# A change to a kernel

A Trainium2 kernel in Tile for eight cores. Each change is traced through the code before it is run; then its result is given, and at the end why.

## The inputs

From the reference program:

~~~python
kernel_name = 'mk_adj_resnorm_d2_adj_r2_9432c3'
~~~

The reference program's inputs, by name, type and shape, before any split over the cores:

~~~text
x: bfloat16 [5120, 64]
adj: bfloat16 [5120, 5120]
L0_gnn_W_u: bfloat16 [64, 64]
L0_gnn_diag_u: bfloat16 [2048]
L0_gnn_par_u: bfloat16 [2]
L0_gnn_W_i: bfloat16 [64, 64]
L0_gnn_diag_i: bfloat16 [3072]
L0_gnn_par_i: bfloat16 [2]
L0_gnn_ln_gamma: bfloat16 [64]
L0_gnn_ln_beta: bfloat16 [64]
L1_gnn_W: bfloat16 [64, 64]
L1_gnn_b: bfloat16 [64]
~~~

## The kernel

This version passes the check below. Lines that stand in the diff are not repeated here, as marked.

~~~python
from concourse import bass, mybir
BF = mybir.dt.bfloat16
# ... lines 3 to 8 stand in the diff
EPS = 1e-5
PIECES = ((0, 1), (2, 3), (4,))
G1 = 384
def input_shard_spec():
    return {"x": (SHARD, None), "adj": (None, SHARD)}
def cols(ap, a):
    return ap[:, a:512:4] if a < 4 else ap[:, 512:640]
def kernel(tc, ins, outs):
    nc = tc.nc
    V, S, T, P, Y = nc.vector, nc.scalar, nc.tensor, nc.gpsimd, nc.sync
    out = outs[0]
    adj = ins["adj"]
    with (
        tc.sbuf_pool(name="big", bufs=1) as big,
        tc.sbuf_pool(name="work", bufs=1) as wk,
        tc.psum_pool(name="ps", bufs=1) as ps,
    ):
        A = big.tile([128, 40, 640], BF, name="A")
        AT = big.tile([128, 5, 40, 128], BF, name="AT")
        eall = big.tile([128, 8, 5 * 65], BF, name="eall")
        recv = [big.tile([128, 8, len(pc) * 64], BF, name=f"recv{i}") for i, pc in enumerate(PIECES)]
        zall = [big.tile([128, 8, len(pc) * 64], BF, name=f"zall{i}") for i, pc in enumerate(PIECES)]
# ... lines 31 to 58 stand in the diff
                out=A[:, 5 * g : 5 * g + 4, lo:hi],
# ... lines 60 to 139 stand in the diff
            pt = bank(7, [128, 400], F32, "pt")
# ... lines 141 to 156 stand in the diff
            def pass1(cs, k):
                for a in range(5):
                    for c in cs:
                        T.matmul(
                            pt[:, 65 * c : 65 * c + 65], lhsT=A[:, 5 * k + a, 128 * c : 128 * c + 128],
                            rhs=eall[:, k, 65 * a : 65 * a + 65],
                            start=first[0], stop=(k == 7 and a == 4), skip_group_check=True,
                        )
# ... lines 165 to 230 stand in the diff
            ptv = pt[:, 0:325].rearrange("p (c f) -> p c f", f=65)
            V.tensor_copy(t[:, 0:3, :], ptv[:, 0:3, 0:64])
            ph = [bank(a, [128, 8, 64], F32, f"ph{a}") for a in range(5)]
            opened = set()
            def pass2(a, k, cs, last):
                for c in cs:
                    T.matmul(ph[a][:, k, :], lhsT=AT[:, c, 5 * k + a, :], rhs=t[:, c, :],
                             start=(a not in opened), stop=(last and c == cs[-1]), skip_group_check=True)
# ... lines 239 to 246 stand in the diff
                    pass2(a, k, C1, False)
            pass1(C2, 7)
# ... lines 249 to 255 stand in the diff
                for ai, a in enumerate(pc):
                    for k in range(8):
                        pass2(a, k, C2, True)
                    if a % 2 == 0:
                        S.copy(hs[:, :, ai, :], ph[a][:])
                    else:
                        V.tensor_copy(hs[:, :, ai, :], ph[a][:])
                inc = cc.remote_dma_broadcast_einops(
# ... lines 264 to 278 stand in the diff
            dinv = wk.tile([128, 5], F32, name="dinv")
            V.tensor_scalar(dinv[:], degl[:], 1e-30, None, ALU.max)
# ... lines 281 to 310 stand in the diff
                V.reciprocal(rs1, rs1)
                V.tensor_tensor(m, m, rs1, ALU.mult)
                V.scalar_tensor_tensor(m, sm[:, 3, :], 2.0, m, ALU.mult, ALU.add)
# ... lines 314 to 385 stand in the diff
~~~

## The check

Each version is built for the chip and then run in the instruction-level simulator with its race detector on. The run must end, and the outputs must be finite and agree with the reference within bounds. A version can fail by a data race, a semaphore race, a deadlock, NaN or inf, wrong values, a read of memory that it has not written, or a refusal by the build. The simulator fills memory that was never written with NaN and refuses most reads of bytes that still belong to an earlier tile. Tile gives a tile its slot at its first write; tiles of one tag take their slots in the order in which the code first writes them, while other ready work may be reordered; a deadlock over slots is found when the kernel is built.

## Change 1, to the kernel above

~~~diff
--- before.py
+++ after.py
@@ -3,6 +3,7 @@
 F32 = mybir.dt.float32
 ALU = mybir.AluOpType
 ACTF = mybir.ActivationFunctionType
+ENG = mybir.EngineType
 AX = mybir.AxisListType
 SHARD = ("core_a", "core_b", "hbm")
 GROUPS = [list(range(8))]
@@ -31,28 +32,13 @@
         gath = big.tile([128, 8, 320], BF, name="gath")
         def bank(n, shape, dt, name):
             return ps.tile(shape, dt, name=name, tag=f"b{n}")
-        du, di = ins["L0_gnn_diag_u"], ins["L0_gnn_diag_i"]
-        dTu = wk.tile([4, 640], BF, name="dTu")
-        dTi = wk.tile([5, 640], BF, name="dTi")
-        V.memset(dTu[:, 128:640], 0.0)
-        V.memset(dTi[:, 0:128], 0.0)
         xb = wk.tile([128, 5, 64], BF, name="xb")
-        wst = wk.tile([128, 64], BF, name="wst")
+        d40 = wk.tile([40, 128], BF, name="d40")
+        wui = wk.tile([128, 2, 64], BF, name="wui")
         par = wk.tile([128, 4], BF, name="par")
         gd = wk.tile([128, 2, 128], BF, name="gd")
         bb = wk.tile([128, 64], BF, name="bb")
         w1 = wk.tile([128, 128], BF, name="w1")
-        P.memset(w1[:], 0.0)
-        Y.dma_start(out=xb[:, 0:4, :], in_=ins["x"][0:512, :].rearrange("(p a) f -> p a f", a=4))
-        S.dma_start(out=dTi[1:5, :], in_=di[512:3072].rearrange("(b p) -> b p", p=640))
-        Y.dma_start(out=xb[:, 4, :], in_=ins["x"][512:640, :])
-        S.dma_start(out=dTi[0:1, 128:640], in_=di[0:512].unsqueeze(0))
-        Y.dma_start(out=wst[0:64, :], in_=ins["L0_gnn_W_u"][:, :])
-        S.dma_start(out=dTu[3:4, 0:128], in_=du[1920:2048].unsqueeze(0))
-        S.dma_start(out=dTu[0:3, :], in_=du[0:1920].rearrange("(b p) -> b p", p=640))
-        Y.dma_start(out=wst[64:128, :], in_=ins["L0_gnn_W_i"][:, :])
-        Y.dma_start(out=par[:, 0:2], in_=ins["L0_gnn_par_u"][:].partition_broadcast(128))
-        S.dma_start(out=par[:, 2:4], in_=ins["L0_gnn_par_i"][:].partition_broadcast(128))
         def load(g, lo, hi):
             r0 = 640 * g
             Y.dma_start(
@@ -60,80 +46,102 @@
                 in_=adj[r0 : r0 + 512, lo:hi].rearrange("(p a) c -> p a c", a=4),
             )
             Y.dma_start(out=A[:, 5 * g + 4, lo:hi], in_=adj[r0 + 512 : r0 + 640, lo:hi])
-        for g in range(2):
+        manual = tc.manual_schedule(engines={ENG.PE, ENG.DVE, ENG.Activation, ENG.SP, ENG.Pool})
+        manual.__enter__()
+        Y.dma_start(out=xb[:, 0:4, :], in_=ins["x"][0:512, :].rearrange("(p a) f -> p a f", a=4))
+        S.dma_start(out=d40[0:16, :], in_=ins["L0_gnn_diag_u"][:].rearrange("(r p) -> r p", p=128))
+        Y.dma_start(out=xb[:, 4, :], in_=ins["x"][512:640, :])
+        S.dma_start(out=d40[16:40, :], in_=ins["L0_gnn_diag_i"][:].rearrange("(r p) -> r p", p=128))
+        for g in range(3):
             load(g, 0, G1)
-        S.dma_start(out=w1[0:64, 0:64], in_=ins["L1_gnn_W"][:, :])
-        S.dma_start(out=w1[64:128, 64:128], in_=ins["L1_gnn_W"][:, :])
-        for i, n in enumerate(("L0_gnn_ln_gamma", "L0_gnn_ln_beta")):
-            for r in range(2):
-                S.dma_start(out=gd[:, i, 64 * r : 64 * r + 64], in_=ins[n][:].partition_broadcast(128))
-        S.dma_start(out=bb[:], in_=ins["L1_gnn_b"][:].partition_broadcast(128))
         S.preload_act_table(ACTF.Sqrt)
+        P.memset(w1[:], 0.0)
         idx = wk.tile([128, 136], BF, name="idx")
         P.memset(idx[:], 1.0)
         P.affine_select(idx[:], idx[:], pattern=[[1, 136]], base=-8, channel_multiplier=-1,
                         compare_op=ALU.is_equal, fill=0.0)
         ident = idx[:, 8:136]
-        sel = wk.tile([128, 896], F32, name="sel")
+        for r in range(2):
+            P.dma_start(out=wui[64 * r : 64 * r + 64, 0, :], in_=ins["L0_gnn_W_u"][:, :])
+            P.dma_start(out=wui[64 * r : 64 * r + 64, 1, :], in_=ins["L0_gnn_W_i"][:, :])
+        P.dma_start(out=par[:, 0:2], in_=ins["L0_gnn_par_u"][:].partition_broadcast(128))
+        P.dma_start(out=par[:, 2:4], in_=ins["L0_gnn_par_i"][:].partition_broadcast(128))
+        idd = wk.tile([40, 2, 40], BF, name="idd")
+        P.memset(idd[:], 0.0)
+        P.tensor_copy(idd[0:16, 0, :], ident[0:16, 0:40])
+        P.tensor_tensor(idd[:, 1, :], ident[0:40, 0:40], idd[:, 0, :], ALU.subtract)
+        for r in range(2):
+            P.dma_start(out=w1[64 * r : 64 * r + 64, 64 * r : 64 * r + 64], in_=ins["L1_gnn_W"][:, :])
+        for i, n in enumerate(("L0_gnn_ln_gamma", "L0_gnn_ln_beta")):
+            P.dma_start(out=gd[:, i, 0:64], in_=ins[n][:].partition_broadcast(128))
+        P.dma_start(out=bb[:], in_=ins["L1_gnn_b"][:].partition_broadcast(128))
+        epsc = wk.tile([128, 1], F32, name="epsc")
+        P.memset(epsc[:], EPS)
         cb = wk.tile([128, 128], BF, name="cb")
-        om = wk.tile([128, 2], F32, name="om")
+        om = wk.tile([128, 2], BF, name="om")
         P.memset(cb[:], 0.0)
         P.memset(cb[0:64, 0:64], -1.0 / 64)
         P.memset(cb[64:128, 64:128], -1.0 / 64)
+        P.tensor_tensor(cb[:], cb[:], ident, ALU.add)
         P.memset(om[:], 0.0)
         P.memset(om[0:64, 0:1], 1.0)
         P.memset(om[64:128, 1:2], 1.0)
-        P.tensor_tensor(cb[:], cb[:], ident, ALU.add)
-        epsc = wk.tile([128, 1], F32, name="epsc")
-        P.memset(epsc[:], EPS)
         vpid = nc.vector.partition_id()
+        np_ = len(PIECES)
         with tc.collective(
             replica_groups=GROUPS,
             shared_outs=[eall[:], *[r[:] for r in recv], *[z[:] for z in zall], gath[:]],
-            sems=2 + 2 * len(PIECES),
+            sems=3 + 2 * np_,
         ) as cc:
-            np_ = len(PIECES)
-            sem_e, sem_g, sem_h, sem_z = cc.sems[0], cc.sems[1], cc.sems[2 : 2 + np_], cc.sems[2 + np_ : 2 + 2 * np_]
+            sem_e, sem_g, sem_h, sem_z = cc.sems[0], cc.sems[1:3], cc.sems[3 : 3 + np_], cc.sems[3 + np_ : 3 + 2 * np_]
             xm = wk.tile([128, 5], F32, name="xm")
             V.tensor_reduce(xm[:], xb[:], AX.X, ALU.add)
-            wsum = wk.tile([128, 1], F32, name="wsum")
-            V.tensor_reduce(wsum[:], wst[:], AX.X, ALU.add)
             V.tensor_scalar(xm[:], xm[:], 1.0 / 64, None, ALU.mult)
+            xc = wk.tile([128, 5, 64], F32, name="xc")
+            V.tensor_tensor(xc[:], xb[:], xm[:].unsqueeze(2).to_broadcast([128, 5, 64]), ALU.subtract)
+            eown = wk.tile([128, 5, 65], BF, name="eown")
+            V.memset(eown[:, :, 64:65], 1.0)
+            pxx = bank(2, [128, 3, 128], BF, "pxx")
+            for q in range(3):
+                n = 128 if q < 2 else 64
+                T.transpose(pxx[0:n, q, :], xb[:].rearrange("p a f -> p (a f)")[:, 128 * q : 128 * q + n], ident)
+            xt = wk.tile([128, 3, 128], BF, name="xt")
+            V.tensor_copy(xt[:, 0:2, :], pxx[:, 0:2, :])
+            V.tensor_copy(xt[0:64, 2, :], pxx[0:64, 2, :])
+            wsum = wk.tile([128, 2], F32, name="wsum")
+            V.tensor_reduce(wsum[:], wui[:], AX.X, ALU.add)
             V.tensor_scalar(wsum[:], wsum[:], 1.0 / 64, None, ALU.mult)
+            wc = wk.tile([128, 2, 64], BF, name="wc")
+            V.tensor_tensor(wc[:], wui[:], wsum[:].unsqueeze(2).to_broadcast([128, 2, 64]), ALU.subtract)
+            pd = bank(0, [128, 5, 2, 8], F32, "pd")
+            for a in range(4):
+                for r in range(4):
+                    T.matmul(pd[32 * r : 32 * r + 32, a, :, :], lhsT=d40[:, a::4], rhs=idd[:, :, r:40:5],
+                             start=True, stop=True, tile_position=(0, 32 * r), skip_group_check=True)
+            T.matmul(pd[:, 4, :, :], lhsT=d40[:], rhs=idd[:, :, 4:40:5], start=True, stop=True, skip_group_check=True)
+            py0 = bank(1, [128, 3, 128], F32, "py0")
+            py1 = bank(3, [128, 2, 128], F32, "py1")
+            yw = [py0[:, 0, :], py0[:, 1, :], py0[:, 2, :], py1[:, 0, :], py1[:, 1, :]]
+            for a in range(5):
+                r = 64 * (a % 2)
+                T.matmul(yw[a], lhsT=xt[r : r + 64, a // 2, :], rhs=wc[r : r + 64, :, :].rearrange("p i f -> p (i f)"),
+                         start=True, stop=True, skip_group_check=True)
             pp = wk.tile([128, 2], F32, name="pp")
             V.tensor_tensor(pp[:], par[:, 0:4:2], par[:, 1:4:2], ALU.mult)
-            wc = wk.tile([128, 64], BF, name="wc")
-            V.tensor_scalar(wc[:], wst[:], wsum[:, 0:1], None, ALU.subtract)
-            pd = bank(0, [128, 2, 5, 8], F32, "pd")
-            for a in range(5):
-                T.matmul(pd[:, 0, a, :], lhsT=cols(dTu[:], a), rhs=ident[0:4, 0:8], start=True, stop=True)
-                T.matmul(pd[:, 1, a, :], lhsT=cols(dTi[:], a), rhs=idx[0:5, 5:13], start=True, stop=True)
             dloc = wk.tile([128, 2, 5], F32, name="dloc")
             for i in range(2):
-                V.tensor_scalar(dloc[:, i, :].unsqueeze(2), pd[:, i, :, bass.ds(vpid, 1)], pp[:, i : i + 1], None, ALU.mult)
-            xd = wk.tile([128, 5, 2, 64], BF, name="xd")
-            V.tensor_tensor(xd[:, :, 0, :], xb[:], dloc[:, 0, :].unsqueeze(2).to_broadcast([128, 5, 64]), ALU.mult)
-            V.tensor_tensor(xd[:, :, 1, :], xb[:], dloc[:, 1, :].unsqueeze(2).to_broadcast([128, 5, 64]), ALU.mult)
-            pxt = bank(1, [128, 5, 128], BF, "pxt")
+                V.tensor_scalar(dloc[:, i, :].unsqueeze(2), pd[:, :, i, bass.ds(vpid, 1)], pp[:, i : i + 1], None, ALU.mult)
             for a in range(5):
-                T.transpose(pxt[:, a, :], xd[:, a, :, :].rearrange("p i f -> p (i f)"), ident)
-            xc = wk.tile([128, 5, 64], F32, name="xc")
-            V.tensor_tensor(xc[:], xb[:], xm[:].unsqueeze(2).to_broadcast([128, 5, 64]), ALU.subtract)
-            xdt = wk.tile([128, 5, 128], BF, name="xdt")
-            V.tensor_copy(xdt[:], pxt[:])
-            pe = bank(0, [128, 5, 64], F32, "pe")
+                V.scalar_tensor_tensor(xc[:, a, :], yw[a][:, 0:64], dloc[:, 0, a : a + 1], xc[:, a, :], ALU.mult, ALU.add)
             for a in range(5):
-                T.matmul(pe[:, a, :], lhsT=xdt[:, a, :], rhs=wc[:], start=True, stop=True)
-            eown = wk.tile([128, 5, 65], BF, name="eown")
-            V.memset(eown[:, :, 64:65], 1.0)
-            V.tensor_tensor(eown[:, :, 0:64], pe[:], xc[:], ALU.add)
+                V.scalar_tensor_tensor(eown[:, a, 0:64], yw[a][:, 64:128], dloc[:, 1, a : a + 1], xc[:, a, :], ALU.mult, ALU.add)
             inc = cc.remote_dma_broadcast_einops(
                 eall[:], eown[:].rearrange("p a f -> p (a f)"), remote_sem=sem_e, repeat="R p f -> S p R f"
             )
             cc.wait_inc(sem_e, inc, acquire=[eall[:]])
             gate = wk.tile([1, 64], BF, name="gate")
-            Y.dma_start(out=gate[:], in_=eown[0:1, 0, 0:64])
-            for g in range(2, 8):
+            Y.dma_start(out=gate[:], in_=eown[0:1, 4, 0:64])
+            for g in range(3, 8):
                 load(g, 0, G1)
             for g in range(8):
                 load(g, G1, 640)
@@ -141,16 +149,16 @@
             evac = [0]
             def copy_out(dst, src):
                 evac[0] += 1
-                if evac[0] % 5 in (1, 3):
+                if evac[0] % 2:
+                    V.tensor_copy(dst, src)
+                else:
                     S.copy(dst, src)
-                else:
-                    V.tensor_copy(dst, src)
             rot = [0]
             def transposes(cs, js, banks):
                 tp = bank(banks[rot[0] % len(banks)], [128, len(cs), len(js), 128], BF, "tp")
                 rot[0] += 1
-                for ci, c in enumerate(cs):
-                    for ji, j in enumerate(js):
+                for ji, j in enumerate(js):
+                    for ci, c in enumerate(cs):
                         T.transpose(tp[:, ci, ji, :], A[:, j, 128 * c : 128 * c + 128], ident)
                 copy_out(AT[:, cs[0] : cs[-1] + 1, js[0] : js[-1] + 1, :], tp[:])
             first = [True]
@@ -165,66 +173,62 @@
                         first[0] = False
             C1, C2 = [0, 1, 2], [3, 4]
             LAG = 3
-            allb = [0, 1, 2, 3, 4, 5, 6]
-            def trans1(k):
+            allb = [4, 5, 6, 2, 0, 1, 3]
+            def params():
+                P.tensor_copy(gd[:, :, 64:128], gd[:, :, 0:64])
+                pg = bank(0, [128, 2, 128], BF, "pg")
+                for i in range(2):
+                    T.transpose(pg[:, i, :], gd[:, i, :], ident)
+                gcol = wk.tile([128, 1], F32, name="gcol")
+                V.tensor_copy(gcol[:], pg[:, 0, 0:1])
+                bth = wk.tile([128, 128], BF, name="bth")
+                V.tensor_scalar(bth[:], pg[:, 1, :], 0.5, None, ALU.mult)
+                cb2 = wk.tile([128, 128], BF, name="cb2")
+                P.tensor_scalar(cb2[:], cb[:], 2.0, None, ALU.mult)
+                pcw = bank(1, [128, 128], F32, "pcw")
+                T.matmul(pcw[:], lhsT=cb[:], rhs=w1[:], start=True, stop=True)
+                cw2 = wk.tile([128, 128], BF, name="cw2")
+                V.tensor_scalar(cw2[:], pcw[:], 2.0, None, ALU.mult)
+                r1 = wk.tile([128, 2, 65], BF, name="r1")
+                V.tensor_scalar(r1[:, :, 0:64], pcw[:].rearrange("p (a f) -> p a f", a=2), gcol[:, 0:1], None, ALU.mult)
+                P.tensor_scalar(r1[:, :, 64:65], om[:].unsqueeze(2), gcol[:, 0:1], None, ALU.mult)
+                r2 = wk.tile([128, 2, 2], BF, name="r2")
+                P.tensor_copy(r2[:, :, 0:1], om[:].unsqueeze(2))
+                P.tensor_scalar(r2[:, :, 1:2], om[:].unsqueeze(2), gcol[:, 0:1], gcol[:, 0:1], ALU.mult, ALU.mult)
+                pX = bank(2, [128, 320], F32, "pX")
+                pxc = bank(0, [128, 320], F32, "pxc")
+                pgx = bank(3, [128, 3, 128], F32, "pgx")
+                for q in range(3):
+                    n = 128 if q < 2 else 64
+                    for dst, rhs in ((pX, cw2), (pxc, cb2)):
+                        T.matmul(dst[:, 128 * q : 128 * q + n], lhsT=xt[0:n, q, :], rhs=rhs[0:n, 0:n], start=True, stop=False)
+                        T.matmul(dst[:, 128 * q : 128 * q + n], lhsT=bth[0:n, :], rhs=rhs[0:n, 0:n], start=False, stop=True)
+                    T.matmul(pgx[0:n, q, :], lhsT=cb2[0:n, 0:n], rhs=xt[0:n, q, :], start=True, stop=False)
+                    T.matmul(pgx[0:n, q, :], lhsT=cb2[0:n, 0:n], rhs=bth[0:n, :], start=False, stop=True)
+                X = wk.tile([128, 5, 64], F32, name="X")
+                S.copy(X[:].rearrange("p a f -> p (a f)"), pX[:])
+                x2c = wk.tile([128, 5, 64], F32, name="x2c")
+                S.copy(x2c[:].rearrange("p a f -> p (a f)"), pxc[:])
+                sqx = wk.tile([128, 5, 64], F32, name="sqx")
+                P.tensor_tensor(sqx[:], x2c[:], x2c[:], ALU.mult)
+                gxt = wk.tile([128, 3, 128], F32, name="gxt")
+                V.tensor_scalar(gxt[:, 0:2, :], pgx[:, 0:2, :], gcol[:, 0:1], None, ALU.mult)
+                V.tensor_scalar(gxt[0:64, 2, :], pgx[0:64, 2, :], gcol[0:64, 0:1], None, ALU.mult)
+                s5 = wk.tile([128, 5], F32, name="s5")
+                V.tensor_reduce(s5[:], sqx[:], AX.X, ALU.add)
+                sel = wk.tile([128, 896], BF, name="sel")
+                P.memset(sel[:], 1.0)
+                P.affine_select(sel[:], sel[:], pattern=[[1, 896]], base=-384, channel_multiplier=-1,
+                                compare_op=ALU.is_equal, fill=0.0)
+                return r1, r2, X, x2c, gxt, s5, sel
+            for k in range(8):
                 transposes(C1, [5 * k, 5 * k + 1], allb)
                 transposes(C1, [5 * k + 2, 5 * k + 3], allb)
                 transposes(C1, [5 * k + 4], allb)
-            for k in range(8):
-                trans1(k)
+                if k == 2:
+                    r1, r2, X, x2c, gxt, s5, sel = params()
                 if k >= LAG:
                     pass1(C1, k - LAG)
-                if k == 4:
-                    pg = bank(0, [128, 2, 128], BF, "pg")
-                    for i in range(2):
-                        T.transpose(pg[:, i, :], gd[:, i, :], ident)
-                    gcol = wk.tile([128, 1], F32, name="gcol")
-                    V.tensor_copy(gcol[:], pg[:, 0, 0:1])
-                    bth = wk.tile([128, 128], BF, name="bth")
-                    V.tensor_scalar(bth[:], pg[:, 1, :], 0.5, None, ALU.mult)
-                    pcw = bank(1, [128, 128], F32, "pcw")
-                    T.matmul(pcw[:], lhsT=cb[:], rhs=w1[:], start=True, stop=True)
-                    cw2 = wk.tile([128, 128], BF, name="cw2")
-                    V.tensor_scalar(cw2[:], pcw[:], 2.0, None, ALU.mult)
-                    r1 = wk.tile([128, 2, 65], BF, name="r1")
-                    V.tensor_scalar(r1[:, :, 0:64], pcw[:].rearrange("p (a f) -> p a f", a=2), gcol[:, 0:1], None, ALU.mult)
-                    P.tensor_scalar(r1[:, :, 64:65], om[:].unsqueeze(2), gcol[:, 0:1], None, ALU.mult)
-                    r2 = wk.tile([128, 2, 2], BF, name="r2")
-                    P.tensor_copy(r2[:, :, 0:1], om[:].unsqueeze(2))
-                    P.tensor_scalar(r2[:, :, 1:2], om[:].unsqueeze(2), gcol[:, 0:1], gcol[:, 0:1], ALU.mult, ALU.mult)
-                    cb2 = wk.tile([128, 128], BF, name="cb2")
-                    P.tensor_scalar(cb2[:], cb[:], 2.0, None, ALU.mult)
-                    pxx = bank(2, [128, 3, 128], BF, "pxx")
-                    for q in range(3):
-                        n = 128 if q < 2 else 64
-                        T.transpose(pxx[0:n, q, :], xb[:].rearrange("p a f -> p (a f)")[:, 128 * q : 128 * q + n], ident)
-                    xt = wk.tile([128, 3, 128], BF, name="xt")
-                    V.tensor_copy(xt[:, 0:2, :], pxx[:, 0:2, :])
-                    V.tensor_copy(xt[0:64, 2, :], pxx[0:64, 2, :])
-                    pX = bank(3, [128, 320], F32, "pX")
-                    pxc = bank(4, [128, 320], F32, "pxc")
-                    pgx = bank(5, [128, 3, 128], F32, "pgx")
-                    for q in range(3):
-                        n = 128 if q < 2 else 64
-                        for dst, rhs in ((pX, cw2), (pxc, cb2)):
-                            T.matmul(dst[:, 128 * q : 128 * q + n], lhsT=xt[0:n, q, :], rhs=rhs[0:n, 0:n], start=True, stop=False)
-                            T.matmul(dst[:, 128 * q : 128 * q + n], lhsT=bth[0:n, :], rhs=rhs[0:n, 0:n], start=False, stop=True)
-                        T.matmul(pgx[0:n, q, :], lhsT=cb2[0:n, 0:n], rhs=xt[0:n, q, :], start=True, stop=False)
-                        T.matmul(pgx[0:n, q, :], lhsT=cb2[0:n, 0:n], rhs=bth[0:n, :], start=False, stop=True)
-                    X = wk.tile([128, 5, 64], F32, name="X")
-                    S.copy(X[:].rearrange("p a f -> p (a f)"), pX[:])
-                    x2c = wk.tile([128, 5, 64], F32, name="x2c")
-                    V.tensor_copy(x2c[:].rearrange("p a f -> p (a f)"), pxc[:])
-                    sqx = wk.tile([128, 5, 64], F32, name="sqx")
-                    P.tensor_tensor(sqx[:], x2c[:], x2c[:], ALU.mult)
-                    s5 = wk.tile([128, 5], F32, name="s5")
-                    V.tensor_reduce(s5[:], sqx[:], AX.X, ALU.add)
-                    gxt = wk.tile([128, 3, 128], F32, name="gxt")
-                    V.tensor_scalar(gxt[:, 0:2, :], pgx[:, 0:2, :], gcol[:, 0:1], None, ALU.mult)
-                    V.tensor_scalar(gxt[0:64, 2, :], pgx[0:64, 2, :], gcol[0:64, 0:1], None, ALU.mult)
-                    P.memset(sel[:], 1.0)
-                    P.affine_select(sel[:], sel[:], pattern=[[1, 896]], base=-384, channel_multiplier=-1,
-                                    compare_op=ALU.is_equal, fill=0.0)
             for k in range(8 - LAG, 8):
                 pass1(C1, k)
             t = wk.tile([128, 5, 64], BF, name="t")
@@ -239,8 +243,8 @@
                     opened.add(a)
             rot[0] = 0
             for k in range(8):
-                transposes(C2, [5 * k, 5 * k + 1, 5 * k + 2, 5 * k + 3], [5, 6])
-                transposes(C2, [5 * k + 4], [5, 6])
+                transposes(C2, [5 * k, 5 * k + 1, 5 * k + 2], [5, 6])
+                transposes(C2, [5 * k + 3, 5 * k + 4], [5, 6])
                 if k >= 1:
                     pass1(C2, k - 1)
                 for a in range(5):
@@ -249,7 +253,7 @@
             V.tensor_copy(t[:, 3:5, :], ptv[:, 3:5, 0:64])
             deg = wk.tile([128, 5], F32, name="deg")
             V.tensor_scalar(deg[:].unsqueeze(2), ptv[:, :, 64:65], 1.0, None, ALU.add)
-            hss = []
+            dsp = wk.tile([128, 5, 2], BF, name="dsp")
             for i, pc in enumerate(PIECES):
                 nb = len(pc)
                 hs = wk.tile([128, 8, nb, 64], BF, name=f"hs{i}")
@@ -264,15 +268,16 @@
                     recv[i][:], hs[:].rearrange("p k a f -> p k (a f)"), remote_sem=sem_h[i], rearrange="R p S f -> S p R f"
                 )
                 cc.wait_inc(sem_h[i], inc, acquire=[recv[i][:]])
-                hss.append(hs)
-            pdg = bank(5, [128, 4], F32, "pdg")
+            V.tensor_copy(dsp[:, :, 0], deg[:])
+            V.tensor_tensor(dsp[:, :, 1], deg[:], dsp[:, :, 0], ALU.subtract)
+            pdg = bank(5, [128, 4, 2], F32, "pdg")
             for a in range(4):
                 for c in range(4):
                     o = 384 - 128 * c + a
-                    T.matmul(pdg[:, a : a + 1], lhsT=sel[:, o : o + 509 : 4], rhs=deg[:, c : c + 1],
+                    T.matmul(pdg[:, a, :], lhsT=sel[:, o : o + 509 : 4], rhs=dsp[:, c, :],
                              start=(c == 0), stop=(c == 3), skip_group_check=True)
             degl = wk.tile([128, 5], F32, name="degl")
-            V.tensor_copy(degl[:, 0:4], pdg[:])
+            V.tensor_reduce(degl[:, 0:4], pdg[:], AX.X, ALU.add)
             V.tensor_copy(degl[:, 4:5], deg[:, 4:5])
             pos = wk.tile([128, 5], F32, name="pos")
             V.tensor_scalar(pos[:], degl[:], 0.0, None, ALU.is_gt)
@@ -281,30 +286,32 @@
             S.activation(dinv[:], dinv[:], ACTF.Sqrt)
             V.reciprocal(dinv[:], dinv[:])
             V.tensor_tensor(dinv[:], dinv[:], pos[:], ALU.mult)
-            zs, sts = [], []
-            for i, pc in enumerate(PIECES):
-                nb = len(pc)
-                n = 64 * nb
-                a0 = pc[0]
-                q = a0 // 2
+            L = [dict() for _ in PIECES]
+            def ln_a(i):
+                d, pc = L[i], PIECES[i]
+                n, q = 64 * len(pc), pc[0] // 2
                 pht = bank((6, 5, 6)[i], [128, 128], F32, "pht")
                 for s in range(8):
                     T.matmul(pht[0:n, :], lhsT=recv[i][:, s, :], rhs=ident, start=(s == 0), stop=(s == 7))
-                sq = wk.tile([128, 128], BF, name=f"sq{i}")
-                S.activation(sq[0:n, :], pht[0:n, :], ACTF.Square)
-                htb = wk.tile([128, 128], BF, name=f"htb{i}")
-                V.tensor_copy(htb[0:n, :], pht[0:n, :])
-                hx = wk.tile([128, 128], F32, name=f"hx{i}")
-                V.tensor_tensor(hx[0:n, :], pht[0:n, :], gxt[0:n, q, :], ALU.mult)
+                d["sq"] = wk.tile([128, 128], BF, name=f"sq{i}")
+                d["htb"] = wk.tile([128, 128], BF, name=f"htb{i}")
+                d["hx"] = wk.tile([128, 128], BF, name=f"hx{i}")
+                S.activation(d["sq"][0:n, :], pht[0:n, :], ACTF.Square)
+                V.tensor_copy(d["htb"][0:n, :], pht[0:n, :])
+                V.tensor_tensor(d["hx"][0:n, :], pht[0:n, :], gxt[0:n, q, :], ALU.mult)
+            def ln_b(i):
+                d, pc = L[i], PIECES[i]
+                nb = len(pc)
+                n, a0 = 64 * nb, pc[0]
                 pst = bank((0, 1, 2)[i], [128, 2, 68], F32, "pst")
-                T.matmul(pst[:, 0:nb, 65:67], lhsT=sq[0:n, :], rhs=r2[0:n, 0:nb, :], start=True, stop=True, skip_group_check=True)
-                T.matmul(pst[:, 0:nb, 0:65], lhsT=htb[0:n, :], rhs=r1[0:n, 0:nb, :], start=False, stop=True, skip_group_check=True)
-                T.matmul(pst[:, 0:nb, 67:68], lhsT=hx[0:n, :], rhs=om[0:n, 0:nb].unsqueeze(2), start=False, stop=True, skip_group_check=True)
-                st = wk.tile([128, 6, nb], F32, name=f"st{i}")
-                rs1, rs2, m, nm = st[:, 0, :], st[:, 1, :], st[:, 2, :], st[:, 3, :]
+                T.matmul(pst[:, 0:nb, 65:67], lhsT=d["sq"][0:n, :], rhs=r2[0:n, 0:nb, :], start=True, stop=True, skip_group_check=True)
+                T.matmul(pst[:, 0:nb, 0:65], lhsT=d["htb"][0:n, :], rhs=r1[0:n, 0:nb, :], start=False, stop=True, skip_group_check=True)
+                T.matmul(pst[:, 0:nb, 67:68], lhsT=d["hx"][0:n, :], rhs=om[0:n, 0:nb].unsqueeze(2), start=False, stop=True, skip_group_check=True)
+                st = d["st"] = wk.tile([128, 6, nb], F32, name=f"st{i}")
+                rs1, rs2, m = st[:, 0, :], st[:, 1, :], st[:, 2, :]
                 sv = pst[:, 0:nb, 64:68].rearrange("p a s -> p s a")
                 S.activation(rs1, sv[:, 1, :], ACTF.Sqrt, bias=epsc[:, 0:1], scale=1.0 / 64)
-                sm = wk.tile([128, 4, nb], F32, name=f"sm{i}")
+                sm = d["sm"] = wk.tile([128, 4, nb], F32, name=f"sm{i}")
                 V.tensor_copy(sm[:], sv)
                 V.scalar_tensor_tensor(m, sm[:, 0, :], -1.0 / 64, sm[:, 0, :], ALU.mult, ALU.mult)
                 V.tensor_tensor(m, m, sm[:, 2, :], ALU.add)
@@ -314,72 +321,104 @@
                 V.tensor_tensor(m, m, rs1, ALU.mult)
                 V.tensor_tensor(m, m, s5[:, a0 : a0 + nb], ALU.add)
                 S.activation(rs2, m, ACTF.Sqrt, bias=epsc[:, 0:1], scale=1.0 / 64)
-                yv = wk.tile([128, nb, 64], F32, name=f"yv{i}")
+                yv = d["yv"] = wk.tile([128, nb, 64], F32, name=f"yv{i}")
                 for ai in range(nb):
                     V.scalar_tensor_tensor(yv[:, ai, :], pst[:, ai, 0:64], st[:, 0, ai : ai + 1], X[:, a0 + ai, :],
                                            ALU.mult, ALU.add)
+            def ln_c(i):
+                d, pc = L[i], PIECES[i]
+                nb, a0 = len(pc), pc[0]
+                st = d["st"]
+                rs2, m = st[:, 1, :], st[:, 2, :]
                 V.reciprocal(rs2, rs2)
                 V.tensor_tensor(m, rs2, dinv[:, a0 : a0 + nb], ALU.mult)
-                z = wk.tile([128, nb, 64], BF, name=f"z{i}")
-                V.tensor_tensor(z[:], yv[:], m.unsqueeze(2).to_broadcast([128, nb, 64]), ALU.mult)
+                z = d["z"] = wk.tile([128, nb, 64], BF, name=f"z{i}")
+                V.tensor_tensor(z[:], d["yv"][:], m.unsqueeze(2).to_broadcast([128, nb, 64]), ALU.mult)
                 inc = cc.remote_dma_broadcast_einops(
                     zall[i][:], z[:].rearrange("p a f -> p (a f)"), remote_sem=sem_z[i], repeat="R p f -> S p R f"
                 )
                 cc.wait_inc(sem_z[i], inc, acquire=[zall[i][:]])
-                zs.append(z)
-                sts.append((st, sm))
-            x1s = []
-            for i, pc in enumerate(PIECES):
-                nb = len(pc)
-                a0 = pc[0]
-                st, sm = sts[i]
-                rs1, rs2, nm = st[:, 0, :], st[:, 1, :], st[:, 3, :]
-                phr = bank((5, 6, 7)[i], [128, nb, 64], F32, "phr")
+            def hrow(i):
+                nb = len(PIECES[i])
+                phr = L[i]["phr"] = bank((5, 6, 7)[i], [128, nb, 64], F32, "phr")
                 for s in range(8):
                     T.matmul(phr[:], lhsT=ident, rhs=recv[i][:, s, :].rearrange("p (a f) -> p a f", f=64),
                              start=(s == 0), stop=(s == 7))
-                V.scalar_tensor_tensor(nm, sm[:, 0, :], -1.0 / 64, rs1, ALU.mult, ALU.mult)
+            def resid(i):
+                d, pc = L[i], PIECES[i]
+                nb, a0 = len(pc), pc[0]
+                st, sm = d["st"], d["sm"]
+                V.scalar_tensor_tensor(st[:, 3, :], sm[:, 0, :], -1.0 / 64, st[:, 0, :], ALU.mult, ALU.mult)
                 hg = wk.tile([128, nb, 64], F32, name=f"hg{i}")
-                V.tensor_tensor(hg[:], phr[:], gd[:, 0:1, 0:64].to_broadcast([128, nb, 64]), ALU.mult)
-                x1 = wk.tile([128, nb, 64], F32, name=f"x1{i}")
+                V.tensor_tensor(hg[:], d["phr"][:], gd[:, 0:1, 0:64].to_broadcast([128, nb, 64]), ALU.mult)
+                x1 = d["x1"] = wk.tile([128, nb, 64], F32, name=f"x1{i}")
                 for ai in range(nb):
                     V.scalar_tensor_tensor(hg[:, ai, :], hg[:, ai, :], st[:, 0, ai : ai + 1], x2c[:, a0 + ai, :],
                                            ALU.mult, ALU.add)
                     V.tensor_scalar(x1[:, ai, :], hg[:, ai, :], st[:, 3, ai : ai + 1], st[:, 1, ai : ai + 1], ALU.add, ALU.mult)
-                x1s.append(x1)
+            ln_a(0)
+            ln_b(0)
+            ln_a(1)
+            ln_c(0)
+            ln_b(1)
+            ln_a(2)
+            ln_c(1)
+            ln_b(2)
+            ln_c(2)
+            hrow(0)
+            hrow(1)
             py = [bank((3, 4, 0, 1, 2)[c], [128, 64], F32, f"py{c}") for c in range(5)]
-            for i, pc in enumerate(PIECES):
-                for ai, a in enumerate(pc):
-                    T.matmul(py[a][:], lhsT=ident, rhs=zs[i][:, ai, :], start=True, stop=False, skip_group_check=True)
-            for i, pc in enumerate(PIECES):
-                last = i == len(PIECES) - 1
-                rows = [(k, ai, a) for k in range(8) for ai, a in enumerate(pc)]
-                order = [(r, c) for c in range(5) for r in rows] if last else [(r, c) for r in rows for c in range(5)]
-                for (k, ai, a), c in order:
-                    T.matmul(
-                        py[c][:], lhsT=cols(A[:, 5 * k + a, :], c), rhs=zall[i][:, k, 64 * ai : 64 * ai + 64],
-                        start=False, stop=(last and (k, ai, a) == rows[-1]), skip_group_check=True,
-                    )
+            def own(i):
+                for ai, a in enumerate(PIECES[i]):
+                    T.matmul(py[a][:], lhsT=ident, rhs=L[i]["z"][:, ai, :], start=True, stop=False, skip_group_check=True)
+            def pass3(i, c, k, last):
+                for ai, a in enumerate(PIECES[i]):
+                    T.matmul(py[c][:], lhsT=cols(A[:, 5 * k + a, :], c), rhs=zall[i][:, k, 64 * ai : 64 * ai + 64],
+                             start=False, stop=(last and ai == len(PIECES[i]) - 1), skip_group_check=True)
+            for i in range(np_):
+                own(i)
+            hrow(2)
+            for i in range(np_):
+                resid(i)
+            for k in range(8):
+                for c in range(5):
+                    pass3(0, c, k, False)
             fin = wk.tile([128, 5, 64], BF, name="fin")
             fs = wk.tile([128, 4, 5], F32, name="fs")
-            for i, pc in enumerate(PIECES):
-                for ai, a in enumerate(pc):
-                    u = wk.tile([128, 64], F32, name=f"u{a}")
-                    V.scalar_tensor_tensor(u[:], py[a][:], dinv[:, a : a + 1], bb[:], ALU.mult, ALU.add)
-                    V.scalar_tensor_tensor(u[:], u[:], 0.0, x1s[i][:, ai, :], ALU.max, ALU.add, accum_out=fs[:, 0, a : a + 1])
-                    V.tensor_scalar(fs[:, 1, a : a + 1], fs[:, 0, a : a + 1], -1.0 / 64, None, ALU.mult)
-                    w = wk.tile([128, 64], F32, name=f"w{a}")
-                    S.activation(w[:], u[:], ACTF.Square, bias=fs[:, 1, a : a + 1], accum_out=fs[:, 2, a : a + 1])
-                    S.activation(fs[:, 3, a : a + 1], fs[:, 2, a : a + 1], ACTF.Sqrt, bias=epsc[:, 0:1], scale=1.0 / 64)
-                    V.reciprocal(fs[:, 3, a : a + 1], fs[:, 3, a : a + 1])
-                    V.tensor_scalar(fin[:, a, :], u[:], fs[:, 1, a : a + 1], fs[:, 3, a : a + 1], ALU.add, ALU.mult)
-            inc = cc.remote_dma_broadcast_einops(
-                gath[:], fin[:].rearrange("p a f -> p (a f)"), remote_sem=sem_g, repeat="R p f -> S p R f"
-            )
-            cc.wait_inc(sem_g, inc, acquire=[gath[:]])
+            us = {}
+            def fin_a(a):
+                i = next(i for i, pc in enumerate(PIECES) if a in pc)
+                u = us[a] = wk.tile([128, 64], F32, name=f"u{a}")
+                V.scalar_tensor_tensor(u[:], py[a][:], dinv[:, a : a + 1], bb[:], ALU.mult, ALU.add)
+                V.scalar_tensor_tensor(u[:], u[:], 0.0, L[i]["x1"][:, a - PIECES[i][0], :], ALU.max, ALU.add,
+                                       accum_out=fs[:, 0, a : a + 1])
+                V.tensor_scalar(fs[:, 1, a : a + 1], fs[:, 0, a : a + 1], -1.0 / 64, None, ALU.mult)
+                w = wk.tile([128, 64], F32, name=f"w{a}")
+                S.activation(w[:], u[:], ACTF.Square, bias=fs[:, 1, a : a + 1], accum_out=fs[:, 2, a : a + 1])
+                S.activation(fs[:, 3, a : a + 1], fs[:, 2, a : a + 1], ACTF.Sqrt, bias=epsc[:, 0:1], scale=1.0 / 64)
+            def fin_b(a):
+                V.reciprocal(fs[:, 3, a : a + 1], fs[:, 3, a : a + 1])
+                V.tensor_scalar(fin[:, a, :], us[a][:], fs[:, 1, a : a + 1], fs[:, 3, a : a + 1], ALU.add, ALU.mult)
+            def gather(lo, hi, sem):
+                inc = cc.remote_dma_broadcast_einops(
+                    gath[:, :, 64 * lo : 64 * hi], fin[:, lo:hi, :].rearrange("p a f -> p (a f)"),
+                    remote_sem=sem, repeat="R p f -> S p R f",
+                )
+                cc.wait_inc(sem, inc, acquire=[gath[:]])
+            for c in range(5):
+                for i in range(1, np_):
+                    for k in range(8):
+                        pass3(i, c, k, i == np_ - 1 and k == 7)
+                fin_a(c)
+                if c >= 1:
+                    fin_b(c - 1)
+            fin_b(4)
+            gather(0, 3, sem_g[0])
+            gather(3, 5, sem_g[1])
         ov = out[:, :].rearrange("(k n) f -> k n f", k=8)
         Y.dma_start(
             out=ov[:, 0:512, :].rearrange("k (p a) f -> p k (a f)", a=4),
             in_=gath[:, :, 0:256],
         )
         S.dma_start(out=ov[:, 512:640, :].rearrange("k p f -> p k f"), in_=gath[:, :, 256:320])
+        manual.__exit__(None, None, None)
~~~

### Trace

1. Hunks in order.
 - `ENG` is added.
 - `dTu`, `dTi` and `wst` give way to `d40` [40,128] and `wui` [128,2,64].
 - `tc.manual_schedule` covers all five engines, and loads are reordered, many now issued on Pool. `idd` is new, `sel` and `om` become BF, and there are 9 semaphores.
 - The front is rewritten: `pxx` (b2), `pd` (b0), `py0` (b1), `py1` (b3), with `xt`, `wc` and `eown`.
 - `copy_out` alternates engines, `transposes` loops swap, and `allb` is reordered.
 - `params()` moves to k == 2, on banks 0, 1, 2, 0, 3.
 - C2 transposes split 3+2, and the degree goes through `dsp` into `pdg` [128,4,2].
 - The layer norm becomes `ln_a`, `ln_b`, `ln_c`, `hrow` and `resid`.
 - The final gather is two sends on `sem_g[0]` and `sem_g[1]`.

2. Does `d40` give the right diagonal? It holds 16 + 24 = 40 rows of 128, and core k owns rows 5k to 5k+4. For a < 4, partition p = 32r+j holds node 4p+a, which is row 5k+r and column 4j+a. `lhsT=d40[:, a::4]` has 32 columns and `rhs=idd[:, :, r:40:5]` has 2x8. At r=0 the indices are 0, 5, ..., 35; at r=3 they are 3, ..., 38. The tail uses 4, ..., 39. Output `pd[32r:32r+32, a, :, :]` therefore holds 16 values per partition. `idd[0:16, 0, :]` masks users, and `ident - idd[:, 0, :]` leaves items. Every byte of `idd` is written by the memset and those two operations. The index arithmetic holds.

3. Can the `pd` matmuls disturb each other? Each has `start=True` and is alone in its columns. A later start clears written-bits in its bank and quadrants but no data, and nothing accumulates. All have row position 0 and differ only in column tile; the Trainium skill's PSUM page permits different column tiles in one bank. The total is 5*2*8*4 = 320 bytes, inside one bank.

4. Is the reordered product the same? `pxx` transposes `xb` in blocks of 128, 128 and 64. `xt[0:64, q]` is a = 2q and `xt[64:128, q]` is a = 2q+1. `wui` is loaded into both halves, so `wc[r:r+64]` has the right weights for r = 0 and 64. `yw[a]` is 128 columns: the u half and the i half. The two `scalar_tensor_tensor` loops scale them by `dloc` and add `xc`. Each reads one PSUM tensor. `xt[64:128, 2, :]` is unwritten, but a = 4 has r = 0 and `params` uses n = 64. Values agree with the old `pe + xc`.

5. Which array rows do these five matmuls use? `r = 64 * (a % 2)` with
 `lhsT=xt[r : r + 64, a // 2, :]`:
 a=0 is rows 0-63 into `py0[:, 0, :]`;
 a=1 is rows 64-127 into `py0[:, 1, :]`;
 a=2 is rows 0-63 into `py0[:, 2, :]`;
 a=3 is rows 64-127 into `py1[:, 0, :]`;
 a=4 is rows 0-63 into `py1[:, 1, :]`.
 `py0` is 3*128*4 = 1536 bytes, one bank (b1); `py1` is 1024 bytes in b3. All outputs span 128 partitions, hence all four quadrants. Each is 128 fp32 columns.

6. Does anything keep a=0 and a=1 apart? They are adjacent on PE, and the operands of both are ready together: `xt` blocks 0 and 1 come from one copy, and `wc` from one instruction. No wait lies between them. The Trainium skill's PSUM page says different row tiles may not access one bank at the same time and that software must synchronise them; it reports the collision error from four fp32 columns up, and here there are 128. Its TensorE page says matmuls in distinct row groups run concurrently, starting about 4 ns apart. In-order completion does not separate the writes. Tile gives two PE writes of one tile queue order only. So (0,1), (1,2) and (3,4) are unordered accesses to one bank and the same quadrants. Disjoint columns do not help.

7. Did the earlier code have such pairs? Its visible K=64 operands, such as `xt[0:n]`, `bth[0:n]` and `htb[0:n]`, all start at partition 0, so they overlap the rows of their K=128 neighbours. The row-64 tile is new here.

8. Do the slots close a cycle under program order? Bank 0: `pd` is read by `dloc`, then `tp` at rotation 4, `pg`, `pxc`. `pg` is read by `gcol` and `bth` before `pxc` is first written. Bank 6: `pht` 0 is read only in `ln_a(0)`, before `ln_a(2)`. Bank 5: `pdg` is read into `degl`, then `pht` 1, then `phr` 0. Bank 7: `pt` is finished at `deg`, before `hrow(2)`. The readers of each `pst` all stand in `ln_b`, before `py` is written. Every release precedes the next first write in the text, so that order is feasible.

9. Is the degree sum sound? `dsp[:, :, 0]` rounds `deg`, and plane 1 holds the remainder. Each a is a closed group of four matmuls before the next starts. The reduce over two columns gives [128,4]. `hx` and `om` in bf16 round only one cross term of the variance.

10. Is `gd[:, :, 64:128]` filled before its transpose? `P.tensor_copy(gd[:, :, 64:128], gd[:, :, 0:64])` comes first. `om`, `cb`, `bb`, `par` and `epsc` all keep writers before their readers.

11. Could the two gathers meet on a semaphore? They use `sem_g[0]` and `sem_g[1]`, and write columns 0:192 and 192:320. The output DMAs follow both waits. How `acquire` over all of `gath` is treated while the second half lands is not shown.

12. Weighing: arithmetic, slots and initialisation trace clean. The standing fault is step 6: on every schedule, row tiles 0 and 64 write bank 1 back to back with no synchronisation. It is met early, before the first broadcast. The uncertainty is whether the simulator's detector models concurrent row tiles or treats PE as serial. The forecast is a PSUM bank conflict at `py0`.

Verdict before the run: it fails with a data race (chance of passing: 42 in 100).

### Result

The version failed with a data race.

~~~text
concourse.bass_interp.WorkerRaceCondition: Worker process crashed during simulation: 1 (exit code 1), 2 (exit code 1), 3 (exit code 1), 4 (exit code 1), 5 (exit code 1), 6 (exit code 1), 7 (exit code 1), 8 (exit code 1)
Worker 1 raised bass_rust.PsumBankConflict: PSUM bank conflict (core 0): PE WRITE(py0_205) and the earlier PE WRITE(py0_205) both use PSUM bank 2, partitions 0-31, and nothing orders them: the earlier instruction is PE instruction #42 and engine PE is only synchronized with PE instructions through #6. PSUM collision: two Tensor Engine matmuls from different row tiles (stationary operands at SBUF partitions 0 and 64, tiling mode 64x128) write the same PSUM bank quadrant (partitions 0-127 and 0-127) without ordering. The PE array runs different row tiles of one tiling mode concurrently; on trn2  [cut]
Prior Instruction I-207 :  PE Matmult wait:S[DVE_88]>=9 out=[dt.float32@py0_205_set:[[384, 128], [1, 128]]] in=[dt.bfloat16@wc_185_set:[[128, 64], [1, 128]], dt.bfloat16@xt_179_set:[[384, 64], [1, 128]]] start_tensor_calc=True stop_tensor_calc=True tile_size=(64, 128) tile_position=(0, 0) ldweights=False  layer=timed_kernel
Current Instruction I-208 :  PE Matmult out=[dt.float32@py0_205_set+128:[[384, 128], [1, 128]]] in=[dt.bfloat16@wc_185_set+8192:[[128, 64], [1, 128]], dt.bfloat16@xt_179_set+24576:[[384, 64], [1, 128]]] start_tensor_calc=True stop_tensor_calc=True tile_size=(64, 128) tile_position=(64, 0) ldweights=False  layer=timed_kernel
Prior Instruction Traceback:
File "kernel.py", line 127, in kernel
T.matmul(yw[a], lhsT=xt[r : r + 64, a // 2, :], rhs=wc[r : r + 64, :, :].rearrange("p i f -> p (i f)"),
~~~

## Trying a fix

Step 6 found it. I-207 is a=0, tile_position (0, 0); I-208 is a=1, position (64, 0). Both write py0_205, PSUM bank 2 by the message's numbering, through `yw`; the sentence on trn2 is cut. `yw` must give each row tile its own bank.

~~~diff
--- before.py
+++ after.py
@@ -122,5 +122,5 @@
             py0 = bank(1, [128, 3, 128], F32, "py0")
             py1 = bank(3, [128, 2, 128], F32, "py1")
-            yw = [py0[:, 0, :], py0[:, 1, :], py0[:, 2, :], py1[:, 0, :], py1[:, 1, :]]
+            yw = [py0[:, 0, :], py1[:, 0, :], py0[:, 1, :], py1[:, 1, :], py0[:, 2, :]]
             for a in range(5):
                 r = 64 * (a % 2)
~~~

Now a=0, 2, 4 (row tile 0) share `py0`, and a=1, 3 (row tile 64) share `py1`, so no pair from steps 6's list meets in a bank. Sizes stay 1536 and 1024 bytes, both tiles keep their tags, and every reader goes through `yw`. The row-64 operands occur nowhere else in print. The remaining risk is a later fault that the early stop hid, such as the split gather's two acquires of `gath`. Chance of passing: 82 in 100.

The patched version passed the check.

In the simulator, the matmuls on the row tiles that start at partitions 0 and 64 may write `py0` and `py1` with no wait between them; the patched version was not run on a chip. The patch cures the fault, adds no wait and gives up nothing of the change. "must give each row tile its own bank" is too strong: ordering the writes would also do. The run shows no fault from the two acquires of `gath`.

## Why change 1 failed

The rule, from the message and the Trainium skill's PSUM page: different row tiles of one tiling mode run concurrently, and may not write one bank quadrant without ordering. Before the change, the projection used `lhsT=xdt[:, a, :]` with `rhs=wc[:]`, all 128 rows, so no two of its matmuls lay in different row tiles. The skill page reports error 1004 on trn2 for such writes at four or more fp32 columns per matmul. This kernel on a chip: not run.

The trace in hindsight. The verdict before the run was right, and so was its reason. Steps 5 and 6 decided it and hold: row starts 0 and 64 alternate while `py0` takes a = 0, 1, 2. Step 3 is wrong in its wording: the a = 4 matmul into `pd` spans all 128 array columns, and for each a < 4 four matmuls write the same PSUM columns on different quadrants. Its conclusion stands, because all of them have row position 0 and write disjoint elements. The "bank 1" of step 12 is the tag `b1`, not the bank number of the message.

The result settles step 12's doubt: the checker does model concurrent row tiles. That the patched version passes also shows that the two gathers of step 11 raise no fault in the simulator, though not how `acquire` is treated between them, and supports the slot order in step 8. Step 7 covers only printed operands, as it says.

To carry over. When a change slices a matmul's stationary operand at a new start partition such as 64, list which PSUM bank each row tile writes, and check that no two different row tiles of one tiling mode write the same bank quadrant without ordering between the writes.
